# A change to a kernel

A Trainium2 kernel in raw Bass. Each change is traced through the code before it is run; then its result is given, and at the end why.

## The inputs

From the reference program:

~~~python
kernel_name = 'mk_hybrid_d2_jaxref_r8_c460b9'
~~~

The reference program's inputs, by name, type and shape:

~~~text
L0_attn_a_x: float32 [1, 2048, 256]
L0_attn_a_Wq: float32 [256, 256]
L0_attn_a_Wk: float32 [256, 256]
L0_attn_a_Wv: float32 [256, 256]
L0_attn_a_Wo: float32 [256, 256]
L0_attn_b_Wq: float32 [256, 256]
L0_attn_b_Wk: float32 [256, 256]
L0_attn_b_Wv: float32 [256, 256]
L0_attn_b_Wo: float32 [256, 256]
L0_ffn_w_gate: float32 [1024, 256]
L0_ffn_w_up: float32 [1024, 256]
L0_ffn_w_down: float32 [256, 1024]
L1_attn_a_W_attn: float32 [256, 768]
L1_attn_a_W_proj: float32 [256, 256]
L1_attn_a_lambda_q1: float32 [256]
L1_attn_a_lambda_k1: float32 [256]
L1_attn_a_lambda_q2: float32 [256]
L1_attn_a_lambda_k2: float32 [256]
L1_attn_b_Wkv: float32 [256, 64]
L1_attn_b_Wkup: float32 [64, 256]
L1_attn_b_Wvup: float32 [64, 256]
L1_attn_b_Wq: float32 [256, 256]
L1_attn_b_Wqr: float32 [256, 64]
L1_attn_b_Wkr: float32 [64, 64]
L1_attn_b_Wo: float32 [256, 256]
L1_ffn_weight: float32 [256, 256]
L1_ffn_scale: float32 [256]
~~~

## The kernel

This version passes the check below. Parts that the changes do not touch are left out, as marked.

~~~python
from contextlib import ExitStack
import numpy as np
import concourse.bass as bass
from concourse import mybir
F32 = mybir.dt.float32
F32R = mybir.dt.float32r
BF16 = mybir.dt.bfloat16
I32 = mybir.dt.int32
ALU = mybir.AluOpType
ACT = mybir.ActivationFunctionType
AX = mybir.AxisListType
P = 128
T, D, HID = 2048, 256, 1024
H, DH = 16, 16
NB = T // P
CH = 512
NC = T // CH
BPC = CH // P
KD = D // P
# ... lines 20 to 25 stand in the diff
ROPE = 64
LATENT = 64
LN_EPS = 1e-5
EPS = 1e-7
LOWEST = -3.0e38
# ... lines 31 to 33 left out
LAG = 2
SETS = 3
# ... lines 36 to 42 stand in the diff
    def next(self):
        self.k += 1
        return self.base + self.k
# ... lines 46 to 73 stand in the diff
        self.max_rows_in = s("max_rows_in")
        self.rope_in = s("rope_in")
        self.slot_ready = s("slot_ready")
        self.slot_free = s("slot_free")
        self.neg_ready = s("neg_ready")
        self.rows_high = s("rows_high")
        self.shift_exp = s("shift_exp")
        self.rest_ready = s("rest_ready")
        self.rest_used = s("rest_used")
        self.score_ready = s("score_ready")
        self.exp_done = s("exp_done")
        self.mask_done = s("mask_done")
# ... lines 86 to 163 stand in the diff
    ctx = ExitStack()
    with ctx:
        def sb(name, shape, dt=F32):
            return ctx.enter_context(nc.sbuf_tensor(name, shape, dt))
        def sem(name):
            return ctx.enter_context(nc.semaphore(name))
        def sb_at(name, shape, dt, offset):
            return nc.alloc_sbuf_tensor_at(name, shape, dt, offset=offset)
        def next_offset():
            return (nc.sbuf_base + 31) // 32 * 32
# ... lines 174 to 181 stand in the diff
        k_at = next_offset()
        KR = sb("KR", [P, 2 * NP * T], F32R)
        KF = sb_at("KF", [P, 2 * NP * T], F32, k_at)
        PF = sb("PF", [P, SETS * HG * CH])
        PT = PF[:].rearrange("p (u j t) -> p u j t", u=SETS, j=HG)
        wa_at = next_offset()
        WA = sb("WA", [P, 6144])
        RQ = sb_at("RQ", [P, 2, T], F32R, wa_at)
        wb_at = next_offset()
        WB = sb("WB", [P, 4096])
        RK = sb_at("RK", [P, 2, T], F32R, wb_at)
        WC = sb("WC", [P, 3072])
        MASK = sb("MASK", [P, CH], BF16)
        JUNK = sb("JUNK", [P, BPC * D], BF16)
        OS = sb("OS", [P, CH])
        IDF = sb("IDF", [P, P])
# ... lines 198 to 204 left out
        MX = sb("MX", [P, NC, 2 * NP * BPC])
        MRH = sb("MRH", [2 * NP * BPC, P], F32R)
        MRL = sb("MRL", [2 * NP * BPC, P], F32R)
        EM = sb("EM", [P, 2, BPC, HG])
# ... lines 209 to 217 left out
        PS = ctx.enter_context(nc.psum_tensor("PS", [P, 8 * CH], F32))
        bank = lambda b, n=CH, o=0: PS[:, b * CH + o:b * CH + o + n]
# ... lines 220 to 230 left out
        FS = PF[:, 0:(NB - 1) * D].rearrange("p (b d) -> p b d", d=D)
        TRI = PF[:, (NB - 1) * D:(NB - 1) * D + P]
        ONES = PF[:, (NB - 1) * D + P:NB * D]
        VREST = [WC[:, BPC * D * c:BPC * D * (c + 1)].rearrange("p (b d) -> p b d", d=D) for c in range(NC - 1)]
# ... lines 235 to 261 left out
        L0 = Layer("a", True, True, False, sem)
        L1 = Layer("b", False, False, False, sem)
        L2 = Layer("c", True, False, True, sem)
# ... lines 265 to 276 left out
        const_ready = sem("const_ready")
        gp = sem("gp")
        d_ready, d_free = sem("d_ready"), sem("d_free")
        a_ready, a_free = sem("a_ready"), sem("a_free")
# ... lines 281 to 286 left out
        fs_ready = sem("fs_ready")
# ... lines 288 to 298 left out
        ar_in = [sem(f"ar_in{i}") for i in range(AR_RING)]
# ... lines 300 to 311 left out
        PROJ = {"p0": (L0, W0, T ** -0.5), "p1": (L1, W1A, None), "p2": (L2, W2, (DH + ROPE) ** -0.5)}
# ... lines 313 to 316 left out
        D_COUNT, A_COUNT, HT_AT = {}, {}, []
        NORM_OF = {}
        d_total, a_total = 0, 0
        for kind, steps in PROGRAM:
# ... lines 321 to 339 left out
        ar_place, ar_use = [], []
        for n, (tb, _, _, _) in enumerate(L2.tiles):
# ... lines 342 to 348 stand in the diff
        ROPE_DMAS = 16 * 8
        PARTS_ORDER = [("q", 0), ("q", 1), ("k", 0), ("k", 1)]
        N_CONST = 9
        ROPE_PARTS = ((0, 0), (0, 1), (1, 0))
        passed = {n: sem(f"passed_{n}") for n in ("sp", "pool", "dve")}
        def settled(name, engine):
            engine.sem_inc(passed[name], 1)
        @block.sync
        def _(sp):
# ... lines 358 to 396 left out
            def load_stacks(L, group, parity, t=slice(0, T), pieces=range(3)):
                for n in pieces:
                    for dst, w, i in ((QR, "q", (0, 0, 1)[n]), (KR, "k", (0, 1, 0)[n])):
                        x = scr[L.name, w][i, bass.ds(group * (HG * DH), HG * DH), t].rearrange("(q h d) t -> h d q t", q=NP, h=2)
                        for h in range(2):
                            rows = slice(HALF * h + n * DH, HALF * h + (n + 1) * DH)
                            y = dst[rows, bass.ds(parity * (NP * T), NP * T)].bitcast(F32)
                            sp.dma_start(y.rearrange("d (q t) -> d q t", q=NP)[:, :, t], x[h]).then_inc(L.stack_in, 16)
# ... lines 405 to 411 left out
            def max_rows(L, parity, c, ring):
                sp.wait_ge(L.slot_free, ring)
                settled("sp", sp)
                for i, src in enumerate((MRH, MRL)):
                    for x in range(2 * NP):
                        h, q = x // NP, x % NP
                        row = HALF * h + SROWS + i
                        dst = QR[row:row + 1, bass.ds(parity * (NP * T) + (q * T + c * CH), CH)].bitcast(F32)
# ... lines 420 to 440 stand in the diff
                t = slice(c * CH, (c + 1) * CH)
                for n in pieces:
                    dst, w, i = ((RQ, "q", 0), (RK, "k", 0), (RQ, "q", 1), (RK, "k", 1))[n]
                    for h in range(2):
                        sp.dma_start(dst[HALF * h:HALF * (h + 1), i, t].bitcast(F32), scr_r[w][i, :, t]).then_inc(L.rope_in, 16)
# ... lines 446 to 454 left out
            def attention(L):
                if not L.rope:
                    parts_in_dram(L, NC - 1)
                load_chunk(L, NC - 1)
                if L.name == "b":
                    sp.wait_ge(d_free, D_COUNT["B"])
                    sp.dma_start(W1A["o"], km(a["proj"])).then_inc(wo1_in, 16)
                if L.rope:
                    half = NP * T
                    sp.dma_start(KR[SROWS:KROWS, half:2 * half].bitcast(F32), KR[SROWS:KROWS, 0:half].bitcast(F32)).then_inc(L.ones_in, 16)
                    for i in range(NC):
                        sp.wait_ge(ar_out[i], 16 * ar_place.count(i))
                    for n in range(AR_RING):
# ... lines 468 to 488 stand in the diff
                            sp.dma_start(dst, src).then_inc(w2_in, 16)
                        half = ROPE // 2
                        for i in range(2):
                            for h in range(2):
                                o = half * (h if i == 0 else 1 - h)
                                dst = slice(o, o + half)
                                src = slice(half * h, half * (h + 1))
                                sp.dma_start(WQR[i][:, :, dst], km(a["qr"])[:, :, src]).then_inc(w2_in, 16)
                                sp.dma_start(WKR[i][:, dst], a["kr"][:, src]).then_inc(w2_in, 16)
                    continue
                for k, c, d0, a0 in steps:
                    if (k, c) == ("p1", 0):
# ... lines 501 to 507 stand in the diff
                        project(k, c, d0)
                    if k == "ar":
# ... lines 510 to 516 left out
        def _(pool):
# ... lines 518 to 523 left out
            def constant(ins):
                ins.then_inc(const_ready, 1)
                pool.wait_ge(const_ready, consts.next())
# ... lines 527 to 532 left out
            for rows in (slice(0, HALF), slice(HALF, P)):
# ... lines 534 to 537 left out
                link(g_.memset(MKP[rows], 0.0))
                ins = g_.affine_select(out=MKP[rows], in_=MKP[rows], compare_op=ALU.is_ge, fill=LOWEST, base=0,
# ... lines 540 to 546 stand in the diff
            constant(g_.affine_select(out=ZLAST[:], in_=ZLAST[:], compare_op=ALU.is_ge, fill=LOWEST, base=P - 2,
                                      pattern=[[0, 1]], channel_multiplier=-1))
            link(g_.memset(KR[HALF // 2:HALF, :].bitcast(F32), 1.0))
            constant(g_.memset(KR[HALF + HALF // 2:P, :].bitcast(F32), 1.0))
            def suffixes():
                pool.wait_ge(a_free, rest_a0)
                link(g_.memset(TRI, 1.0))
# ... lines 554 to 591 stand in the diff
                    if L.zeros:
# ... lines 593 to 601 stand in the diff
                        pool.wait_ge(w1_in, 16)
                        half = D // 2
                        for n, w in enumerate(("q", "k")):
                            for i in range(2):
                                dst = W1A[w].rearrange("p k (h i d) -> p k h i d", i=2, d=DH // 2)[:, :, :, i, :]
# ... lines 607 to 611 left out
        def _(pe):
# ... lines 613 to 741 left out
            def rest_products():
                for n in range(NB // 2):
                    x = a_bank()
                    for i in range(2):
                        b = 2 * n + i
                        dst = bank(x, D, i * D)
# ... lines 748 to 759 stand in the diff
                        pe.wait_ge(L.slot_free, slots[h][1])
                    ins = mm(bank(slots[h][0], w), QR[rows, t0 + tb * P:t0 + (tb + 1) * P], KR[rows, t0 + s0:t0 + s0 + w],
                             start=True, stop=not masked)
                    if not masked:
                        ins.then_inc(L.slot_ready, 1)
                if masked:
                    for r in range(2):
                        for h in range(2):
                            rows = slice(HALF * h, HALF * (h + 1))
# ... lines 769 to 777 stand in the diff
                            n = ring.next()
# ... lines 779 to 816 stand in the diff
                            ins = mm(dst[h], KR[rows, t0 + sb_ * P:t0 + (sb_ + 1) * P], QR[rows, t0 + c * CH + off:t0 + (c + 1) * CH],
                                     start=True, stop=not L.rope)
                            if not L.rope:
                                ins.then_inc(L.score_ready, 1)
                        if L.rope:
                            for r in range(len(ROPE_PARTS)):
                                for h in range(2):
                                    ins = rope_product(dst[h], h, RK, sb_ * P, P, RQ, c * CH + off, CH - off, r, start=False)
                                    if r == len(ROPE_PARTS) - 1:
# ... lines 826 to 857 stand in the diff
            norm_of = {}
            for kind, steps in PROGRAM:
# ... lines 860 to 877 left out
        def _(act):
# ... lines 879 to 881 left out
            def take(dst, src_of, scale=1.0, rows=P):
                n = na.next() - 1
                act.wait_ge(a_ready, n + 1)
                src = src_of(4 + n % 4)
                if scale == 1.0:
                    return sc.copy(dst, src)
                return sc.mul(dst, src, scale)
# ... lines 889 to 897 left out
            def main(k, c, d0, a0):
# ... lines 899 to 917 left out
                if k in ("p0", "p1", "p2"):
                    L, W, scale = PROJ[k]
                    for i, (w, e) in enumerate(PARTS_ORDER):
# ... lines 921 to 927 left out
                        sc.activation(STG[:, n % 2, 0, :].bitcast(F32R), bank((d0 + i) % 4), ACT.Copy, scale=factor).then_inc(high_ready, 1)
                    if L.rope:
                        for _ in "qk":
                            n = parts.next() - 1
                            act.wait_ge(parts_out[n % 2], 16 * (n // 2))
                            act.wait_ge(rope_ready, rope_parts.next())
# ... lines 934 to 940 stand in the diff
                        act.wait_ge(d_ready, d0 + 2 * m + 1)
                        if n > 2:
                            act.wait_ge(d_free, gates[n - 3])
                        gates.append(d0 + 2 * m + 1)
                        sc.activation(TH[:, n % 2, :], bank((d0 + 2 * m) % 4), ACT.Tanh, scale=0.5).then_inc(tanh_ready, 1)
# ... lines 946 to 949 left out
            def norm_copies(c):
                for k in range(KD):
                    take(HT[:, c, k, :], bank).then_inc(a_free, 1)
            gates = []
            for kind, steps in PROGRAM:
# ... lines 955 to 984 stand in the diff
                    main(k, c, d0, a0)
# ... lines 986 to 989 left out
        def _(dve):
# ... lines 991 to 1036 left out
            def main(k, c, d0, a0):
# ... lines 1038 to 1107 left out
                if k in ("hyp", "hypout"):
# ... lines 1109 to 1135 left out
                    if k == "hypout":
                        done[-1].then_inc(x_done, 1)
# ... lines 1138 to 1159 stand in the diff
                            src = bank((n - 1) % SLOTS, w)
                            y = x + h * NP * BPC
                            if L.rope:
                                if n > 2:
                                    dve.wait_ge(L.slot_free, n - 2)
                                ins = v.tensor_tensor_reduce(out=JUNK[:, h * CH:h * CH + w], in0=src, in1=AR[a % AR_RING][:, 0:w],
                                                             scale=1.0, scalar=LOWEST, op0=ALU.add, op1=ALU.max,
                                                             accum_out=MP[:, i, c, y:y + 1])
                            else:
# ... lines 1169 to 1182 stand in the diff
                        v.tensor_scalar(MRH[:], src, -1.0, None, ALU.mult).then_inc(L.rows_high, 1)
                        dve.wait_ge(L.rows_high, count + 1)
# ... lines 1185 to 1192 stand in the diff
                        dst = ON[:, b0:b0 + BPC, f:f + HG * DH].rearrange("p b (j d) -> p b j d", d=DH)
                        if L.zeros:
                            dve.wait_ge(L.rest_ready, 4 + 2 * (cell + 1))
                            dve.wait_ge(L.rest_used, 2 + cell)
                            v.tensor_tensor(RZ[:], src[:, :, :, DH], TZ[:, c % 2], ALU.add).then_inc(L.out_read, 1)
# ... lines 1198 to 1220 left out
            def attention(L):
                link(v.memset(MP[:], LOWEST))
                if L.zeros:
                    link(v.memset(MP[:, NC], 0.0))
                    link(v.tensor_copy(MP[:, NC, NC - 1, BPC - 1::BPC], ZLAST[:].to_broadcast([P, 2 * NP])))
                if L.rope:
# ... lines 1227 to 1238 stand in the diff
                        dve.wait_ge(const_ready, N_CONST)
                        lambdas()
# ... lines 1241 to 1250 left out
_NAMES = {"x": "L0_attn_a_x", "L0a_q": "L0_attn_a_Wq", "L0a_k": "L0_attn_a_Wk", "L0a_v": "L0_attn_a_Wv", "L0a_o": "L0_attn_a_Wo",
# ... lines 1252 to 1261 left out
    first = (np.arange(P) % DH < DH // 2).astype(np.float32)
# ... lines 1263 to 1267 left out
    given = {k: np.ascontiguousarray(inputs[n]) for k, n in _NAMES.items()}
# ... lines 1269 to 1274 left out
~~~

## The check

Each version is built for the chip and then run in the instruction-level simulator with its race detector on. The run must end, and the outputs must be finite and agree with the reference within bounds. A version can fail by a data race, a semaphore race, a deadlock, NaN or inf, wrong values, a read of memory that it has not written, or a refusal by the build. The simulator fills memory that was never written with NaN and refuses most reads of bytes that still belong to an earlier tile.

## Change 1, to the kernel above

~~~diff
--- before.py
+++ after.py
@@ -20,6 +20,7 @@
 HG = 4
 NG = H // HG
 NP = HG // 2
+VW = DH + 1
 HALF = 64
 SROWS = 3 * DH
 KROWS = SROWS + 2
@@ -36,7 +37,8 @@
 PAIRS = 2
 SLOTS = 3
 AR_RING = 5
-MARGIN = 0.04
+STACK_STEP = 5
+SLACK = 9.0
 class Count:
     def __init__(self, base=0):
         self.base, self.k = base, 0
@@ -46,28 +48,26 @@
 class Layer:
     def __init__(self, name, causal, zeros, rope, sem):
         self.name, self.causal, self.zeros, self.rope = name, causal, zeros, rope
-        self.units = []
-        self.chunk_last = []
-        for c in range(NC):
-            for sb in range(BPC * (c + 1) if causal else NB):
-                self.units.append((c, sb, max(0, sb - BPC * c) * P if causal else 0))
-            self.chunk_last.append(len(self.units) - 1)
-        self.chunk_first = [0] + [u + 1 for u in self.chunk_last[:-1]]
+        self.units, self.chunk_first, self.chunk_last = [], [], []
+        for g in range(NG):
+            for c in range(NC):
+                self.chunk_first.append(len(self.units))
+                for sb in range(BPC * (c + 1) if causal else NB):
+                    self.units.append((g, c, sb, max(0, sb - BPC * c) * P if causal else 0))
+                self.chunk_last.append(len(self.units) - 1)
+        self.n_unit = len(self.units)
+        self.n_group = self.n_unit // NG
         self.jobs = []
-        for tb in range(NB):
-            end = (tb + 1) * P if causal else T
-            for i, s0 in enumerate(range(0, end, CH)):
-                w = min(CH, end - s0)
-                self.jobs += [(p, tb, i, s0, w, causal and s0 + w == end) for p in range(NP)]
-        self.tiles = [(tb, i, s0, w) for p, tb, i, s0, w, _ in self.jobs if p == 0] if rope else []
-        self.n_unit = len(self.units)
-        self.n_exp = NP * self.n_unit
+        for g in range(NG):
+            for tb in range(NB):
+                end = (tb + 1) * P if causal else T
+                for i, s0 in enumerate(range(0, end, CH)):
+                    w = min(CH, end - s0)
+                    self.jobs += [(g, p, tb, i, s0, w, causal and s0 + w == end) for p in range(NP)]
+        self.tiles = [(tb, i, s0, w) for g, p, tb, i, s0, w, _ in self.jobs if p == 0 and g == 0] if rope else []
         self.masked = [u for u in range(self.n_unit) if self.diagonal(u)]
         self.mask_no = {u: NP * n for n, u in enumerate(self.masked)}
-        self.n_mask = NP * len(self.masked)
         self.plan()
-        ring = lambda steps: sum(TAKES[s[0]] for s in steps if s[0] in TAKES)
-        self.r_first, self.r_stage = ring(self.first), ring(self.stage)
         s = lambda x: sem(f"{name}_{x}")
         self.stack_in = s("stack_in")
         self.ones_in = s("ones_in")
@@ -86,78 +86,73 @@
         self.pv_done = s("pv_done")
         self.out_saved = s("out_saved")
         self.out_read = s("out_read")
-        self.v_ready = s("v_ready")
         self.chain = s("chain")
     def diagonal(self, u):
-        c, sb, off = self.units[u]
+        _, c, sb, off = self.units[u]
         return self.causal and sb >= BPC * c
     def plan(self):
-        width = lambda u: (CH - self.units[u][2]) / CH
-        ones, chunk_end = [], {}
-        for n, (p, tb, i, s0, w, diag) in enumerate(self.jobs):
-            ones.append(((1.2 if self.rope else 1.07) * w / CH + (0.34 if self.rope else 0.1), ("max", n)))
-            if n + 1 == len(self.jobs) or self.jobs[n + 1][1] // BPC > tb // BPC:
-                c = tb // BPC
-                ones += [(0.35, ("neg", c)), (0.8, ("mtr", c))]
-                chunk_end[c] = sum(x[0] for x in ones)
-        total = sum(x[0] for x in ones)
-        twos = []
+        width = lambda u: (CH - self.units[u][3]) / CH
+        ones, done_at = [], []
+        for n, (g, p, tb, i, s0, w, diag) in enumerate(self.jobs):
+            ones.append(((1.24 if self.rope else 1.14) * w / CH + (0.34 if self.rope else 0.1), ("max", n)))
+            if n + 1 == len(self.jobs) or self.jobs[n + 1][2] // BPC != tb // BPC:
+                cell = g * NC + tb // BPC
+                ones += [(0.35, ("neg", cell)), (0.8, ("mtr", cell))]
+                done_at.append(sum(x[0] for x in ones))
+        total = done_at[-1]
+        twos, starts = [], []
+        run = 0.0
+        def two(cost, *step):
+            nonlocal run
+            twos.append((cost, step))
+            run += cost
         for u in range(self.n_unit + LAG):
+            if u in self.chunk_first:
+                starts.append(run)
             if u < self.n_unit:
-                twos += [((0.9 if self.rope else 0.25) * width(u) + 0.1, ("score", u, p)) for p in range(NP)]
+                for p in range(NP):
+                    two((0.9 if self.rope else 0.3) * width(u) + 0.1, "score", u, p)
             if u >= LAG:
-                k = u - LAG
-                at = len(twos)
-                twos.insert(at, (1.05 * width(k) + 0.2, ("pv", k)))
-        whole = sum(x[0] for x in twos)
-        start, run = {}, 0.0
+                two(1.05 * width(u - LAG) + 0.2, "pv", u - LAG)
+        whole = run
+        points = [(x, min(total, y + SLACK)) for x, y in zip(starts, done_at)] + [(whole, total)]
+        hull = []
+        for pt in points:
+            while len(hull) > 1 and (hull[-1][1] - hull[-2][1]) * (pt[0] - hull[-2][0]) <= (pt[1] - hull[-2][1]) * (hull[-1][0] - hull[-2][0]):
+                hull.pop()
+            hull.append(pt)
+        def target(x):
+            for (x0, y0), (x1, y1) in zip(hull, hull[1:]):
+                if x <= x1:
+                    return y0 + (y1 - y0) * (x - x0) / (x1 - x0)
+            return total
+        steps, late, run, given, at = [], [], 0.0, 0.0, 0
         for cost, step in twos:
+            while at < len(ones) and given < target(run + cost / 2):
+                given += ones[at][0]
+                steps.append(ones[at][1])
+                at += 1
             if step[0] == "score" and step[1] in self.chunk_first and step[2] == 0:
-                start[self.chunk_first.index(step[1])] = run / whole
+                cell = self.chunk_first.index(step[1])
+                while ("mtr", cell) in [x for _, x in ones[at:at + 200]]:
+                    given += ones[at][0]
+                    steps.append(ones[at][1])
+                    at += 1
+                if self.zeros:
+                    if cell == 0:
+                        steps.append(("rest",))
+                    steps.append(("shift", cell))
+            if late and late[0][0] <= run:
+                steps.append(late.pop(0)[1])
+            steps.append(step)
             run += cost
-        lead = max(chunk_end[c] - start[c] * total for c in range(NC)) + MARGIN * total
-        n_lead, run = 0, 0.0
-        while run < lead:
-            run += ones[n_lead][0]
-            n_lead += 1
-        while ones[n_lead][1][0] == "mtr":
-            n_lead += 1
-        self.first = [s + (0,) for _, s in ones[:n_lead]]
-        if self.zeros:
-            self.first.insert(n_lead // 2, ("rest",))
-        def merge(ahead):
-            steps, late, run, given, at = [], [], 0.0, 0.0, 0
-            work = total + NC * OTR_WORK
-            for cost, step in twos:
-                while at < len(ahead) and given < (run + cost / 2) / whole * work:
-                    given += ahead[at][0]
-                    steps.append(ahead[at][1])
-                    at += 1
-                if step[0] == "score" and step[1] in self.chunk_first and step[2] == 0:
-                    c = self.chunk_first.index(step[1])
-                    need = ("mtr", c, 0)
-                    while need in [s for _, s in ahead[at:]]:
-                        given += ahead[at][0]
-                        steps.append(ahead[at][1])
-                        at += 1
-                    if self.zeros:
-                        steps.append(("shift", c))
-                if late and late[0][0] <= run:
-                    steps.append(late.pop(0)[1])
-                    given += OTR_WORK
-                steps.append(step)
-                run += cost
-                if step[0] == "pv" and step[1] in self.chunk_last:
-                    assert not late
-                    c = self.chunk_last.index(step[1])
-                    steps.append(("save", c))
-                    late.append((run + 3.0, ("otr", c)))
-            steps += [s for _, s in ahead[at:]]
-            return steps + [s for _, s in late]
-        rest = [(x, s + (0,)) for x, s in ones[n_lead:]]
-        self.stage = merge(rest + [(x, s + (1,)) for x, s in ones[:n_lead]])
-        self.last = merge(rest)
-OTR_WORK = 0.8
+            if step[0] == "pv" and step[1] in self.chunk_last:
+                assert not late
+                cell = self.chunk_last.index(step[1])
+                steps.append(("save", cell))
+                late.append((run + 3.0, ("otr", cell)))
+        steps += [x for _, x in ones[at:]]
+        self.steps = steps + [x for _, x in late]
 TAKES = {"max": 2, "mtr": 1, "otr": 1}
 def build(nc, a, out):
     nc.disable_value_cache = True
@@ -174,8 +169,10 @@
         X = sb("X", [P, NB, D])
         HT = sb("HT", [P, NC, KD, CH])
         ON = HT[:].rearrange("p c k t -> p (c k t)").rearrange("p (b d) -> p b d", d=D)
-        VALL = sb("VALL", [P, NB, D])
-        VG = sb("VG", [P, NB, HG, 2 * DH])
+        VO = sb("VO", [P, NB * H * VW + 2 * DH - VW])
+        VALL = VO[:, 0:NB * H * VW].rearrange("p (b h d) -> p b h d", h=H, d=VW)
+        VALUES = VALL[:, :, :, 0:DH]
+        v_tile = lambda b, h: VO[:, (b * H + h) * VW:(b * H + h) * VW + 2 * DH]
         q_at = next_offset()
         QR = sb("QR", [P, 2 * NP * T], F32R)
         QF = sb_at("QF", [P, 2 * NP * T], F32, q_at)
@@ -342,7 +339,6 @@
             ar_place.append(n % NC)
             ar_use.append(ar_place.count(ar_place[n]))
         L_KEY = {"a": "A", "b": "B", "c": "C"}
-        AR_LOADS = [sum(n % AR_RING == r for n in range(len(L2.tiles))) for r in range(AR_RING)]
         block = ctx.enter_context(nc.Block())
         STACK_DMAS = 16 * 12
         ROW_DMAS = 16 * 8
@@ -420,21 +416,34 @@
                         sp.dma_start(dst.rearrange("o (b t) -> o b t", t=P), src[x * BPC:(x + 1) * BPC, :].bitcast(F32))\
                             .then_inc(L.max_rows_in, 16)
             def ar_load(L, n):
-                tb, i, s0, w = L.tiles[n]
+                tb, i, s0, w = L.tiles[n % len(L.tiles)]
                 sp.dma_start(AR[n % AR_RING][:, 0:w], scr_ar[tb, :, s0:s0 + w]).then_inc(ar_in[n % AR_RING], 16)
-            def rows_of(L, steps, group, base, more=True):
+            def attention_steps(L):
                 ring = 0
-                for step in steps:
+                n_tiles = NG * len(L.tiles)
+                stacks = {}
+                for g in range(2, NG):
+                    for i in range(3):
+                        stacks[(g - 1) * L.n_group - 1 + STACK_STEP * i] = (g, i)
+                for step in L.steps:
                     if step[0] in TAKES:
                         ring += TAKES[step[0]]
                     if step[0] == "mtr":
-                        max_rows(L, (group + step[2]) & 1, step[1], base + ring)
-                    if L.rope and step[0] == "max" and L.jobs[step[1]][0] == NP - 1:
+                        g, c = divmod(step[1], NC)
+                        max_rows(L, g & 1, c, ring)
+                    if L.rope and step[0] == "max" and L.jobs[step[1]][1] == NP - 1:
                         n = step[1] // NP + AR_RING
-                        if more or n < len(L.tiles):
-                            sp.wait_ge(L.slot_free, base + ring)
+                        if n < n_tiles:
+                            sp.wait_ge(L.slot_free, ring)
                             settled("sp", sp)
-                            ar_load(L, n % len(L.tiles))
+                            ar_load(L, n)
+                    if step[0] == "pv" and step[1] in stacks:
+                        g, i = stacks[step[1]]
+                        if i == 0:
+                            sp.wait_ge(L.pv_done, (g - 1) * L.n_group)
+                            sp.wait_ge(L.stack_in, (g - 1 + NC) * STACK_DMAS)
+                            settled("sp", sp)
+                        load_stacks(L, g, g & 1, pieces=range(i, i + 1))
             def load_rope(L, c, pieces=range(4)):
                 if c > 0 and pieces[0] == 0:
                     sp.wait_ge(L.rope_in, c * ROPE_DMAS)
@@ -468,21 +477,12 @@
                         ar_load(L, n)
                 sp.wait_ge(L.stack_in, NC * STACK_DMAS)
                 load_stacks(L, 1, 1)
-                rows_of(L, L.first, 0, 0)
-                with sp.Fori(0, NG - 2) as g:
-                    rows_of(L, L.stage, g, g * L.r_stage + L.r_first)
-                    sp.wait_ge(L.pv_done, (g + 1) * L.n_unit)
-                    sp.wait_ge(L.stack_in, (g + (NC + 1)) * STACK_DMAS)
-                    settled("sp", sp)
-                    load_stacks(L, g + 2, g & 1)
-                g = NG - 2
-                rows_of(L, L.stage, g, g * L.r_stage + L.r_first)
-                rows_of(L, L.last, g + 1, (g + 1) * L.r_stage + L.r_first, more=False)
+                attention_steps(L)
             for kind, steps in PROGRAM:
                 if steps is None:
                     attention(att[kind])
                     if kind == "A":
-                        sp.wait_ge(L0.pv_done, NG * L0.n_unit)
+                        sp.wait_ge(L0.pv_done, L0.n_unit)
                         for dst, src in ((W2["q"], km(a["L1b_q"])), (W2["o"], km(a["L1b_o"])), (WN, km(a["hyp_w"])),
                                          (SCALE, a["hyp_scale"].partition_broadcast(P)),
                                          (WKV, km(a["kv"])), (WKUP, a["kup"]), (WVUP, a["vup"])):
@@ -501,7 +501,7 @@
                         sp.wait_ge(l1w_free, 1)
                         sp.dma_start(WAT, km(a["attn"])).then_inc(w1_in, 16)
                     if (k, c) == ("p2", 0):
-                        sp.wait_ge(L1.pv_done, NG * L1.n_unit)
+                        sp.wait_ge(L1.pv_done, L1.n_unit)
                         sp.dma_start(COS, a["cos"]).then_inc(rope_tab_in, 16)
                         sp.dma_start(SIN, a["sin"]).then_inc(rope_tab_in, 16)
                     if k in PROJ:
@@ -540,7 +540,7 @@
                                        pattern=[[HALF, 2], [-1, P]], channel_multiplier=1)
                 link(ins) if rows.start == 0 else constant(ins)
             constant(g_.memset(ONE[:], 1.0))
-            constant(g_.memset(VG[:, :, :, DH:2 * DH], 1.0))
+            constant(g_.memset(VO[:], 1.0))
             link(g_.iota(CNTI[:], [[-P, NB]], base=T - 1, channel_multiplier=-1))
             constant(g_.tensor_copy(CNT[:], CNTI[:]))
             link(g_.memset(ZLAST[:], 0.0))
@@ -554,38 +554,32 @@
                 link(g_.affine_select(out=TRI, in_=TRI, compare_op=ALU.is_gt, fill=0.0, base=0,
                                       pattern=[[-1, P]], channel_multiplier=1))
                 link(g_.memset(ONES, 1.0))
-                g_.tensor_copy(FS[:, NB - 2], VALL[:, NB - 1]).then_inc(fs_ready, 1)
+                sums = FS.rearrange("p b (h d) -> p b h d", d=DH)
+                g_.tensor_copy(sums[:, NB - 2], VALUES[:, NB - 1]).then_inc(fs_ready, 1)
                 for n, b in enumerate(range(NB - 3, -1, -1)):
                     pool.wait_ge(fs_ready, n + 1)
-                    g_.tensor_tensor(FS[:, b], FS[:, b + 1], VALL[:, b + 1], ALU.add).then_inc(fs_ready, 1)
-            def stage(L, g):
-                quarter = NB // 4
-                for i in range(4):
-                    b = slice(quarter * i, quarter * (i + 1))
-                    src = VALL[:, b, bass.ds(g * (HG * DH), HG * DH)].rearrange("p b (j d) -> p b j d", d=DH)
-                    g_.tensor_copy(VG[:, b, :, 0:DH], src).then_inc(L.v_ready, 1)
-                for step in L.stage:
+                    g_.tensor_tensor(sums[:, b], sums[:, b + 1], VALUES[:, b + 1], ALU.add).then_inc(fs_ready, 1)
+            def attention_steps(L):
+                for step in L.steps:
                     if step[0] == "shift":
-                        c = step[1]
-                        pool.wait_ge(L.shift_exp, g * NC + (c + 1))
-                        pool.wait_ge(L.rest_used, g * NC + (c + 1))
+                        cell = step[1]
+                        g, c = divmod(cell, NC)
+                        pool.wait_ge(L.shift_exp, cell + 1)
+                        pool.wait_ge(L.rest_used, cell + 1)
                         settled("pool", pool)
-                        rest = VREST[c][:, :, bass.ds(g * (HG * DH), HG * DH)].rearrange("p b (j d) -> p b j d", d=DH)
+                        rest = VREST[c][:, :, g * HG * DH:(g + 1) * HG * DH].rearrange("p b (j d) -> p b j d", d=DH)
                         g_.tensor_tensor(TV[:, c % 2], rest, EM[:, c % 2].unsqueeze(3).to_broadcast([P, BPC, HG, DH]), ALU.mult)\
                             .then_inc(L.rest_ready, 1)
                         count = CNT[:, BPC * c:BPC * (c + 1)].unsqueeze(2).to_broadcast([P, BPC, HG])
                         g_.tensor_tensor(TZ[:, c % 2], EM[:, c % 2], count, ALU.mult).then_inc(L.rest_ready, 1)
-                    if step[0] != "score":
-                        continue
-                    _, u, q = step
-                    c, sb_, off = L.units[u]
-                    if L.diagonal(u):
+                    if step[0] == "score" and L.diagonal(step[1]):
+                        _, u, q = step
+                        off = L.units[u][3]
                         tile = PT[:, u % SETS, 2 * q:2 * q + 2, off:off + P]
-                        pool.wait_ge(L.exp_done, g * L.n_exp + (NP * u + q + 1))
+                        pool.wait_ge(L.exp_done, NP * u + q + 1)
                         settled("pool", pool)
                         g_.affine_select(out=tile, in_=tile, compare_op=ALU.is_ge, fill=0.0, base=0,
                                          pattern=[[0, 2], [1, P]], channel_multiplier=-1).then_inc(L.mask_done, 1)
-                pool.wait_ge(L.pv_done, (g + 1) * L.n_unit)
             for kind, steps in PROGRAM:
                 if steps is None:
                     L = att[kind]
@@ -593,9 +587,7 @@
                         suffixes()
                         pool.sem_inc(L.rest_used, 2)
                         pool.sem_inc(L.rest_ready, 4)
-                    pool.wait_ge(a_free, A_COUNT[kind])
-                    with pool.Fori(0, NG) as g:
-                        stage(L, g)
+                    attention_steps(L)
                     continue
                 for k, c, d0, a0 in steps:
                     if (k, c) == ("p1", 0):
@@ -748,12 +740,12 @@
                         if b < NB - 1:
                             pe.wait_ge(fs_ready, NB - 1 - b)
                             mm(dst, ONES, FS[:, b], start=True, stop=False)
-                        ins = mm(dst, TRI, VALL[:, b], start=b == NB - 1, stop=True)
+                        ins = mm(dst, TRI, VALUES[:, b], start=b == NB - 1, stop=True)
                     ins.then_inc(a_ready, 1)
-            def max_pair(L, n, slots, off):
-                p, tb, i, s0, w, diag = L.jobs[n]
+            def max_pair(L, n, slots):
+                g, p, tb, i, s0, w, diag = L.jobs[n]
                 masked = diag and not L.rope
-                t0 = off + p * T
+                t0 = (g % 2 * NP + p) * T
                 for h in range(2):
                     rows = slice(HALF * h, HALF * h + SROWS)
                     if slots[h][1]:
@@ -769,9 +761,12 @@
                             ins = mm(bank(slots[h][0], P, w - P), IDP[rows, r, :], MKP[rows, r, :], start=False, stop=r == 1)
                             if r == 1:
                                 ins.then_inc(L.slot_ready, 1)
-            def attention_steps(L, steps, group, base):
-                ring = Count(base)
-                for step in steps:
+            def attention(L):
+                pe.wait_ge(d_free, D_COUNT[L_KEY[L.name]])
+                pe.wait_ge(a_free, rest_a0 if L.zeros else A_COUNT[L_KEY[L.name]])
+                pe.wait_ge(const_ready, N_CONST)
+                ring = Count()
+                for step in L.steps:
                     if step[0] in TAKES:
                         slots = []
                         for _ in range(TAKES[step[0]]):
@@ -779,38 +774,38 @@
                             slots.append(((n - 1) % SLOTS, n - SLOTS if n > SLOTS else None))
                         slot = slots[0][0]
                         if step[0] != "max" and slots[0][1]:
-                            pe.wait_ge(L.slot_free, n - SLOTS)
+                            pe.wait_ge(L.slot_free, slots[0][1])
                     if step[0] == "rest":
                         rest_products()
                     if step[0] == "max":
-                        _, job, nxt = step
-                        tb = L.jobs[job][1]
-                        if group + nxt > 0 and job == 0:
-                            pe.wait_ge(L.stack_in, (NC + group + nxt) * STACK_DMAS)
-                        if group + nxt == 0 and tb % BPC == 0 and (job == 0 or L.jobs[job - 1][1] != tb):
+                        job = step[1]
+                        g, _, tb, i = L.jobs[job][:4]
+                        if g > 0 and tb == 0 and i == 0 and L.jobs[job][1] == 0:
+                            pe.wait_ge(L.stack_in, (NC + g) * STACK_DMAS)
+                        if g == 0 and tb % BPC == 0 and i == 0 and L.jobs[job][1] == 0:
                             pe.wait_ge(L.stack_in, (tb // BPC + 1 if L.causal else NC) * STACK_DMAS)
-                        max_pair(L, job, slots, (group + nxt) % 2 * NP * T)
+                        max_pair(L, job, slots)
                     if step[0] == "mtr":
-                        pe.wait_ge(L.neg_ready, (group + step[2]) * NC + step[1] + 1)
-                        nc.tensor.transpose(bank(slot, P)[0:2 * NP * BPC], MX[:, step[1], :], IDF[:]).then_inc(L.slot_ready, 1)
+                        pe.wait_ge(L.neg_ready, step[1] + 1)
+                        nc.tensor.transpose(bank(slot, P)[0:2 * NP * BPC], MX[:, step[1] % NC, :], IDF[:]).then_inc(L.slot_ready, 1)
                     if step[0] == "otr":
-                        pe.wait_ge(L.out_saved, group * NC + (step[1] + 1))
+                        pe.wait_ge(L.out_saved, step[1] + 1)
                         for i in range(BPC):
                             ins = nc.tensor.transpose(bank(slot, P, i * P), OS[:, i * P:(i + 1) * P], IDF[:])
                         ins.then_inc(L.slot_ready, 1)
                     if step[0] == "score":
                         _, u, q = step
-                        c, sb_, off = L.units[u]
-                        t0 = group % 2 * NP * T + q * T
+                        g, c, sb_, off = L.units[u]
+                        t0 = (g % 2 * NP + q) * T
                         if u in L.chunk_first and q == 0:
-                            pe.wait_ge(L.max_rows_in, (group * NC + c + 1) * ROW_DMAS)
-                        if L.zeros and (group, u, q) == (0, 0, 0):
+                            pe.wait_ge(L.max_rows_in, (g * NC + c + 1) * ROW_DMAS)
+                        if L.zeros and (u, q) == (0, 0):
                             pe.wait_ge(a_free, A_COUNT["A"])
-                        if L.rope and group == 1 and u == 0 and q == 0:
+                        if L.rope and (u, q) == (L.n_group, 0):
                             pe.wait_ge(L.ones_in, 16)
                         n = NP * u + q
                         if n >= PAIRS:
-                            pe.wait_ge(L.exp_done, group * L.n_exp + (n - PAIRS + 1))
+                            pe.wait_ge(L.exp_done, n - PAIRS + 1)
                         dst = [bank(SLOTS + 2 * (n % PAIRS) + h, CH - off) for h in range(2)]
                         for h in range(2):
                             rows = slice(HALF * h, HALF * h + KROWS)
@@ -826,32 +821,19 @@
                                         ins.then_inc(L.score_ready, 1)
                     if step[0] == "pv":
                         u = step[1]
-                        c, sb_, off = L.units[u]
+                        g, c, sb_, off = L.units[u]
                         first, last = u in L.chunk_first, u in L.chunk_last
-                        if first and c == 0:
-                            pe.wait_ge(L.v_ready, group * 4 + 1)
-                        if sb_ % 4 == 0 and c == (sb_ // 4 if L.causal else 0):
-                            pe.wait_ge(L.v_ready, group * 4 + (sb_ // 4 + 1))
-                        if first and group * NC + c > 0:
-                            pe.wait_ge(L.out_saved, group * NC + c)
+                        if first and u > 0:
+                            pe.wait_ge(L.out_saved, g * NC + c)
                         if L.diagonal(u):
-                            pe.wait_ge(L.mask_done, group * L.n_mask + (L.mask_no[u] + NP))
+                            pe.wait_ge(L.mask_done, L.mask_no[u] + NP)
                         else:
-                            pe.wait_ge(L.exp_done, group * L.n_exp + NP * (u + 1))
+                            pe.wait_ge(L.exp_done, NP * (u + 1))
                         for j in range(HG):
-                            ins = mm(PS[32 * j:32 * j + 2 * DH, 7 * CH + off:8 * CH], VG[:, sb_, j, :], PT[:, u % SETS, j, off:CH],
+                            ins = mm(PS[32 * j:32 * j + 2 * DH, 7 * CH + off:8 * CH], v_tile(sb_, HG * g + j), PT[:, u % SETS, j, off:CH],
                                      start=first, stop=last, tile_position=(0, 32 * j), skip_group_check=True)
                         ins.then_inc(L.pv_done, 1)
-            def attention(L):
-                pe.wait_ge(d_free, D_COUNT[L_KEY[L.name]])
-                pe.wait_ge(a_free, rest_a0 if L.zeros else A_COUNT[L_KEY[L.name]])
-                pe.wait_ge(const_ready, N_CONST)
-                attention_steps(L, L.first, 0, 0)
-                for g in range(NG - 1):
-                    attention_steps(L, L.stage, g, g * L.r_stage + L.r_first)
-                g = NG - 1
-                attention_steps(L, L.last, g, g * L.r_stage + L.r_first)
-                pe.wait_ge(L.slot_free, NG * L.r_stage)
+                pe.wait_ge(L.slot_free, ring.k)
                 pe.wait_ge(L.out_saved, NG * NC)
             pe.wait_ge(const_ready, 1)
             norms = Count()
@@ -934,7 +916,8 @@
                             sc.copy(STG[0:ROPE, n % 2, 0, :].bitcast(F32R), TH[0:ROPE, n % 2, :]).then_inc(high_ready, 1)
                     for h in range(2):
                         b0 = BPC * c + 2 * h
-                        take(VALL[:, b0:b0 + 2, :], lambda b: bank(b).rearrange("p (b d) -> p b d", d=D)).then_inc(a_free, 1)
+                        take(VALUES[:, b0:b0 + 2].rearrange("p b h d -> p (b h) d"),
+                             lambda b: bank(b).rearrange("p (x d) -> p x d", d=DH)).then_inc(a_free, 1)
                 if k == "ffn":
                     for m in range(HID // P):
                         n = c_tanh.next()
@@ -955,30 +938,30 @@
                 if steps is None:
                     L = att[kind]
                     act.sem_inc(L.out_read, 1)
-                    with act.Fori(0, NG) as g:
-                        for step in L.stage:
-                            if step[0] == "shift":
-                                c = step[1]
-                                act.wait_ge(L.neg_ready, g * NC + (c + 1))
-                                act.wait_ge(L.rest_ready, g * (2 * NC) + (2 * c + 2))
-                                shift = EM[:, c % 2].rearrange("p b (q h) -> p h q b", h=2)
-                                sc.activation(shift, MX[:, c, :].rearrange("p (h q b) -> p h q b", h=2, q=NP), ACT.Exp, scale=-1.0)\
-                                    .then_inc(L.shift_exp, 1)
-                            if step[0] == "score":
-                                _, u, q = step
-                                off = L.units[u][2]
-                                n = NP * u + q
-                                act.wait_ge(L.score_ready, g * (2 * L.n_exp) + 2 * (n + 1))
-                                if q == 0 and u >= SETS:
-                                    act.wait_ge(L.pv_done, g * L.n_unit + (u - SETS + 1))
-                                b = SLOTS + 2 * (n % PAIRS)
-                                src = PS[:, b * CH:(b + 2) * CH].rearrange("p (h t) -> p h t", h=2)[:, :, 0:CH - off]
-                                sc.activation(PT[:, u % SETS, 2 * q:2 * q + 2, off:CH], src, ACT.Exp).then_inc(L.exp_done, 1)
-                            if step[0] == "save":
-                                c = step[1]
-                                act.wait_ge(L.pv_done, g * L.n_unit + (L.chunk_last[c] + 1))
-                                act.wait_ge(L.out_read, g * NC + (c + 1))
-                                sc.copy(OS[:], bank(7)).then_inc(L.out_saved, 1)
+                    for step in L.steps:
+                        if step[0] == "shift":
+                            cell = step[1]
+                            c = cell % NC
+                            act.wait_ge(L.neg_ready, cell + 1)
+                            act.wait_ge(L.rest_ready, 2 * cell + 2)
+                            shift = EM[:, c % 2].rearrange("p b (q h) -> p h q b", h=2)
+                            sc.activation(shift, MX[:, c, :].rearrange("p (h q b) -> p h q b", h=2, q=NP), ACT.Exp, scale=-1.0)\
+                                .then_inc(L.shift_exp, 1)
+                        if step[0] == "score":
+                            _, u, q = step
+                            off = L.units[u][3]
+                            n = NP * u + q
+                            act.wait_ge(L.score_ready, 2 * (n + 1))
+                            if q == 0 and u >= SETS:
+                                act.wait_ge(L.pv_done, u - SETS + 1)
+                            b = SLOTS + 2 * (n % PAIRS)
+                            src = PS[:, b * CH:(b + 2) * CH].rearrange("p (h t) -> p h t", h=2)[:, :, 0:CH - off]
+                            sc.activation(PT[:, u % SETS, 2 * q:2 * q + 2, off:CH], src, ACT.Exp).then_inc(L.exp_done, 1)
+                        if step[0] == "save":
+                            cell = step[1]
+                            act.wait_ge(L.pv_done, L.chunk_last[cell] + 1)
+                            act.wait_ge(L.out_read, cell + 1)
+                            sc.copy(OS[:], bank(7)).then_inc(L.out_saved, 1)
                     continue
                 pending = None
                 for k, c, d0, a0 in steps:
@@ -1138,22 +1121,22 @@
                         dve.wait_ge(x_done, c + 1)
                     else:
                         link(*done)
-            def attention_steps(L, steps, group, base, chain):
-                ring = Count(base)
+            def attention_steps(L):
+                ring, chain = Count(), Count()
                 def clink(ins):
                     ins.then_inc(L.chain, 1)
                     dve.wait_ge(L.chain, chain.next())
-                for step in steps:
+                for step in L.steps:
                     if step[0] in ("mtr", "otr"):
                         n = ring.next()
                         slot = (n - 1) % SLOTS
                         dve.wait_ge(L.slot_ready, n)
                     if step[0] == "max":
-                        p, tb, i, s0, w, diag = L.jobs[step[1]]
+                        g, p, tb, i, s0, w, diag = L.jobs[step[1]]
                         c, x = tb // BPC, p * BPC + tb % BPC
                         a = step[1] // NP
                         if L.rope and p == 0:
-                            dve.wait_ge(ar_in[a % AR_RING], 16 * ((group + step[2]) * AR_LOADS[a % AR_RING] + a // AR_RING + 1))
+                            dve.wait_ge(ar_in[a % AR_RING], 16 * (a // AR_RING + 1))
                         for h in range(2):
                             n = ring.next()
                             dve.wait_ge(L.slot_ready, n)
@@ -1169,14 +1152,14 @@
                                 ins = v.reduce_max(MP[:, i, c, y:y + 1], src, AX.X)
                             ins.then_inc(L.slot_free, 1)
                     if step[0] == "neg":
-                        c = step[1]
-                        dve.wait_ge(L.slot_free, base + ring.k)
-                        cell = (group + step[2]) * NC + c
+                        cell = step[1]
+                        c = cell % NC
+                        dve.wait_ge(L.slot_free, ring.k)
                         if L.zeros and cell >= NC:
                             dve.wait_ge(L.shift_exp, cell - NC + 1)
                         v.reduce_max(MX[:, c, :], MP[:, :, c].rearrange("p i x -> p x i"), AX.X).then_inc(L.neg_ready, 1)
                     if step[0] == "mtr":
-                        count = (group + step[2]) * NC + step[1]
+                        count = step[1]
                         if count > 0:
                             dve.wait_ge(L.max_rows_in, count * ROW_DMAS)
                         src = bank(slot, P)[0:2 * NP * BPC]
@@ -1185,8 +1168,8 @@
                         v.scalar_tensor_tensor(out=MRL[:], in0=src, scalar=-1.0, in1=MRH[:].bitcast(F32), op0=ALU.mult, op1=ALU.subtract)\
                             .then_inc(L.slot_free, 1)
                     if step[0] == "otr":
-                        c = step[1]
-                        cell = group * NC + c
+                        cell = step[1]
+                        group, c = divmod(cell, NC)
                         src = bank(slot).rearrange("p (b j d) -> p b j d", b=BPC, j=HG)
                         b0 = BPC * c
                         f = group * HG * DH
@@ -1227,12 +1210,7 @@
                     dve.wait_ge(a_free, A_COUNT[L_KEY[L.name]])
                     for i in range(NC):
                         dve.wait_ge(ar_out[i], 16 * ar_place.count(i))
-                chain = Count()
-                attention_steps(L, L.first, 0, 0, chain)
-                for g in range(NG - 1):
-                    attention_steps(L, L.stage, g, g * L.r_stage + L.r_first, chain)
-                g = NG - 1
-                attention_steps(L, L.last, g, g * L.r_stage + L.r_first, chain)
+                attention_steps(L)
             for kind, steps in PROGRAM:
                 if steps is None:
                     if kind == "A":
~~~

### Trace

1. Hunks in order.
- Constants: `VW = 17`, `STACK_STEP`, `SLACK`.
- `Layer`: units and jobs now span all four groups; `v_ready` goes.
- `plan`: one `steps` list, with ones paced by a hull.
- Buffers: `VALL`+`VG` become `VO` [P, 4367], with views `VALUES` and `v_tile`.
- SP: `attention_steps`, with stack loads at pv steps.
- Pool: `memset(VO[:], 1.0)` replaces the memset of `VG`'s upper half; suffix sums read `VALUES`; the copy to `VG` and two waits go.
- PE, ACT, DVE: absolute counts, and pv reads `v_tile`. ACT's projection writes `VALUES`.

2. Bounds of `VO`. The last tile starts at 255·17 = 4335 and ends at 4367, the exact width. SBUF falls: 16384 + 8192 bytes become 17468. `v_tile` holds 16 values, a one, then 15 elements of the following head (for head 15, of the next block). PSUM row 16 of each 32 gets the sum; rows 17–31 get finite extras. The printed reader takes `src[:, :, :, DH]` for the sum. The last tile's tail is covered by the memset.

3. New operands. `VALUES[:, b0:b0+2]` has strides 272, 17, 1; since 272 = 16·17, "(b h)" merges into 32 steps of 17, matching the source's 32×16. Pool's `sums` views are [P, 16, 16] on both sides. `mm(dst, TRI, VALUES[:, b])` streams 256 elements with a step between runs. Every start is 4-byte aligned. These forms are legal by the partition and alignment rules.

4. Stack reloading: could PE wait for a stack whose load waits on a later pv? Group g ≥ 2 loads begin at pv (g-1)·n_group − 1, with pieces 5 and 10 pvs later. Layer a has 40 units per group. Ones cost about 90.1 per group (cells 7.65, 17.6, 27.5, 37.4); twos about 72.1 (5.7, 13.9, 22.1, 30.3). Hull points are (0, 16.6), (5.7, 34.2), (19.7, 61.7), (41.8, 99.1), then slope 1.25. Group 2's max starts at 180.2, so near x = 107. The last load piece is near x = 92, so it comes first.

5. Same question elsewhere. Layer b: ones 163.3, twos 131.2 per group; target is 49.8 + 1.244x, and group 2 begins near x = 222 against a last piece near 156. Layer c: ones 116, twos 113; group 2 begins near x = 169 against about 140. Group 3 in layer a: 270.3 is met near x = 179, against about 164. No cycle here.

6. Stack counts. PE waits `(NC + g) * STACK_DMAS`; chunk loads give NC, group 1 gives one more, each later group another. SP waits `(g - 1 + NC) * STACK_DMAS` before loading g, so earlier increments are complete. `pv_done >= (g-1)*n_group` frees parity g & 1 from group g−2. Max products of g−2 precede its scores, so QR and KR are free.

7. AR ring: 40 tiles per group divide by 5, so `16 * (a // AR_RING + 1)` with global `a` equals the old formula. SP loads n up to 159 under `n < n_tiles`.

8. Flattened counters. ACT's score wait `2 * (n + 1)` matches two increments per step; `pv_done >= u - SETS + 1` protects the PT set. PE waits `out_saved >= g*NC + c` before each new cell in bank 7. Mask, shift, rest and row waits become the old values with the group folded in. For u < SETS in later groups the old code had no wait on the previous group's pv in ACT; now there is one. These agree.

9. Removed waits. Pool's `a_free` wait guarded the copy from `VALL`, now gone. Its final `pv_done` wait guarded `VG`. PE now reads `VO` directly; it waits `a_free` for `A_COUNT` at the start or, for layer a, at score (0, 0), before any pv. The next layer's `take` into `VALUES` follows the last cell's `pv_done`, which ACT itself waits on for `save`. Both directions are covered.

10. The memset. Before, `constant(g_.memset(VG[:, :, :, DH:2 * DH], 1.0))` touched bytes nobody else wrote until Pool's own copies. Now `constant(g_.memset(VO[:], 1.0))` covers every byte of `VALUES`. Which wait puts ACT's first write, `take(VALUES[:, b0:b0 + 2]...)` in p0 chunk 0, after it? `take` waits only on `a_ready`, from PE.

11. PE begins with `pe.wait_ge(const_ready, 1)`, the first constant. The memset follows at least the MKP constant and ONE, so its increment is later than 1. PE's `N_CONST` wait stands in `attention`, after p0; DVE's printed `N_CONST` wait stands beside `lambdas()` at layer A. ACT's part waits go through SP's stores of q and k parts, which need no Pool constant by the printed lines. SP must order its KR loads after Pool's KR memsets, but chunk 0's V take need not follow those.

12. The engines run independent streams and are ordered only through semaphores, as the Trainium skill's architecture overview states. No printed line joins the memset to the V take of chunk 0. Should the memset land late, it would overwrite values with ones. ACT's opening lines and part of its projection are left out, so a wait there is possible; the old code had no need of one for V, and the diff adds none.

13. Weighing. Scheduling, counts, bounds and stack order close. The open place is the whole-`VO` memset on Pool against ACT's projection writes in p0: two writes of the same SBUF bytes with no printed order. The forecast is a data race there, with the unseen ACT lines as the main doubt.

Verdict before the run: it fails with a data race (chance of passing: 45 in 100).

### Result

The version failed with a data race.

~~~text
RaceCondition: Single-core race (core 0)
WRITE(VO) without proper synchronization with prior op WRITE(VO) which is Pool instruction #19, but this WRITE is only synchronized with Pool instructions through #7.
Prior Instruction I-1638 :  PL Memset wait:S[const_ready]>=5 out=[dt.float32@VO_set:[[4367, 128], [1, 4367]]] mode=Const constant=1065353216  update:S[const_ready]++1
Current Instruction I-18644 : ACT TensorCopy wait:S[a_ready]>=5 out=[dt.float32@VO_set:[[4367, 128], [17, 32], [1, 16]]] in=[dt.float32@PS_set+2048:[[4096, 128], [1, 512]]]  update:S[a_free]++1
~~~

## Trying a fix

Steps 10 to 12 found it. Pool #19 is `memset(VO[:], 1.0)`: waiting for `const_ready>=5`, it posts 6. ACT's `take` (stride 17, 32 by 16), through `a_ready>=5`, is covered only through Pool #7. PE's opening wait for 1 must become 6.

~~~diff
--- before.py
+++ after.py
@@ -836,5 +836,5 @@
                 pe.wait_ge(L.slot_free, ring.k)
                 pe.wait_ge(L.out_saved, NG * NC)
-            pe.wait_ge(const_ready, 1)
+            pe.wait_ge(const_ready, 6)
             norms = Count()
             norm_of = {}
~~~

PE's products now follow the sixth constant, and every ACT `take` follows a product through `a_ready`, so the V writes follow the memset. Pool waits for each constant before the next, so later increments do not disturb the wait. Pool's early constants likely need nothing from PE, so no cycle is expected. The main doubt is a later fault that the first race hid, perhaps from Pool's removed end-of-layer wait. Chance of passing: 77 in 100.

The patched version passed the check.

The pass confirms the missing order; the version was not run on a chip. No fault from Pool's removed wait appeared. The patch cures the race but orders more than needed: all PE work after its opening wait now follows six constants. "PE's opening wait for 1 must become 6" is too strong: filling only each head's last column and `VO`'s tail would avoid the overlap. "Likely need nothing from PE" rested on left-out lines.

## Why change 1 failed

The deciding rule, from the architecture page of the Trainium skill, is that engines run in parallel and are ordered only through semaphores. Before the change V went to `VALL`, which the replaced memset did not touch; that memset wrote only `VG`'s upper half. A chip could be harmed: a late memset would replace V with ones (not run).

The trace in hindsight. The forecast was right; steps 10 to 12 decided it. The result settles step 13's doubt about the unseen ACT lines: no wait there covers the memset. Step 11's account of the part waits rested on left-out lines.

One clause of step 8 is false: "no wait on the previous group's pv in ACT". The old save of the last chunk waited on `pv_done` at `g * L.n_unit + (L.chunk_last[c] + 1)`.

Steps 4 and 5 ignore `LAG` in the starts. "(5.7, 34.2), (19.7, 61.7), (41.8, 99.1)" should have x near 4.5, 18.5 and 40.6. "49.8 + 1.244x" becomes about 52.9 + 1.245x from the second point, and "near 156" is about 153. By the same count, step 4's 107 and 92 become about 105.5 and 90.6, and step 5's 222, 169, 179 and 164 become about 220, 168, 178 and 163, while its "about 140" for layer c should be about 142. The load order stands.

Step 10's "until Pool's own copies" is false: they wrote `0:DH`, never those bytes.

To carry over. When separate buffers are merged and a constant fill is widened to the whole, list every engine that writes any of those bytes and find the semaphore wait, direct or through other engines, or on the filling engine itself an explicit drain, that puts each first write after the fill's completion, or keep the fill off those bytes.
